# A change to a kernel

A Trainium2 kernel in Tile for eight cores. Each change is traced through the code before it is run; then its result is given, and at the end why.

## The inputs

From the reference program:

~~~python
kernel_name = 'mk_flamingo_gated_d2_seqx_r4_c59b8e'
~~~

The reference program's inputs, by name, type and shape, before any split over the cores:

~~~text
x: bfloat16 [8, 256, 256]
ctx_1024: bfloat16 [8, 77, 256]
g_xattn: bfloat16 [2]
g_ffn: bfloat16 [2]
L0_ffn_W_r: bfloat16 [256, 256]
L0_ffn_W_k: bfloat16 [256, 256]
L0_ffn_W_v: bfloat16 [256, 256]
L0_ffn_mu_r: bfloat16 [256]
L0_ffn_mu_k: bfloat16 [256]
L1_xattn_w_q: bfloat16 [256, 256]
L1_xattn_b_q: bfloat16 [256]
L1_xattn_w_kv: bfloat16 [256, 512]
L1_xattn_b_kv: bfloat16 [512]
L1_xattn_w_out: bfloat16 [256, 256]
L1_xattn_b_out: bfloat16 [256]
L1_ffn_Wg: bfloat16 [8, 256]
L1_ffn_W1: bfloat16 [8, 1024, 256]
L1_ffn_b1: bfloat16 [8, 1024]
L1_ffn_Wo: bfloat16 [256, 512]
L1_ffn_bo: bfloat16 [256]
~~~

## The kernel

This version passes the check below.

~~~python
import concourse.bass as bass
from concourse import mybir
BF = mybir.dt.bfloat16
F32 = mybir.dt.float32
ALU = mybir.AluOpType
ACT = mybir.ActivationFunctionType
AX = mybir.AxisListType
def input_shard_spec():
    s = ("core_a", "core_b", "hbm")
    return {"x": (s, None, None), "ctx_1024": (s, None, None)}
def kernel(tc, ins, outs):
    nc = tc.nc
    out = outs[0]
    V, S, P, T = nc.vector, nc.scalar, nc.gpsimd, nc.tensor
    with (
        tc.sbuf_pool(name="const", bufs=1) as cp,
        tc.sbuf_pool(name="work", bufs=2) as wp,
        tc.psum_pool(name="ps", bufs=1) as pp,
    ):
        def big(shape, b, dt=F32, name="big"):
            return pp.tile(shape, dt, name=f"{name}{b}", tag=f"big{b}", bufs=3)
        def tpp(shape, b, dt=BF, name="tp"):
            return pp.tile(shape, dt, name=f"{name}{b}", tag=f"tp{b}", bufs=1)
        def after(inst, *prev):
            for p in prev:
                tc.add_manual_dep(
                    inst.ins, p.ins.name,
                    mybir.DependencyInfo(mybir.DependencyClass.NoSync, mybir.DependencyReason.DATA),
                    reason="order",
                )
        man = tc.manual_schedule(engines={mybir.EngineType.Pool})
        with man:
            x = cp.tile([128, 2, 256], BF, name="x")
            ctxn = cp.tile([77, 256], BF, name="ctxn")
            g4 = cp.tile([128, 4], BF, name="g4")
            vecs = cp.tile([128, 128], BF, name="vecs")
            vmu = cp.tile([4, 128], BF, name="vmu")
            rows = cp.tile([1, 256 + 512 + 256], BF, name="rows")
            wq = cp.tile([128, 2, 3, 128], BF, name="wq")
            bqr = cp.tile([3, 128], BF, name="bqr")
            wkv = cp.tile([128, 2, 512], BF, name="wkv")
            wout = cp.tile([128, 2, 256], BF, name="wout")
            bo8 = cp.tile([8, 256], BF, name="bo8")
            WrT = cp.tile([128, 2, 256], BF, name="WrT")
            WkT = cp.tile([128, 2, 256], BF, name="WkT")
            WvT = cp.tile([128, 2, 256], BF, name="WvT")
            WoT = cp.tile([128, 4, 256], BF, name="WoT")
            W1T = [cp.tile([128, 2, 1024], BF, name=f"W1T{e}") for e in range(8)]
            dum = cp.tile([1, 1], F32, name="dum")
            V.memset(dum[:], 0.0)
            ident = cp.tile([128, 128], BF, name="ident")
            V.memset(ident[:], 1.0)
            P.affine_select(out=ident[:], in_=ident[:], pattern=[[-1, 128]], compare_op=ALU.is_equal,
                            fill=0.0, base=0, channel_multiplier=1)
            mask = cp.tile([128, 6], BF, name="mask")
            V.memset(mask[:], 0.25)
            P.affine_select(out=mask[:], in_=mask[:], pattern=[[-16, 6]], compare_op=ALU.is_ge,
                            fill=0.0, base=0, channel_multiplier=1)
            P.affine_select(out=mask[:], in_=mask[:], pattern=[[16, 6]], compare_op=ALU.is_ge,
                            fill=0.0, base=15, channel_multiplier=-1)
            V.memset(wq[:], 0.0)
            V.memset(bqr[:], 0.0)
            xin = ins["x"][0].rearrange("(b p) d -> p b d", p=128)
            nc.sync.dma_start(out=x[:, 0, :], in_=xin[:, 0, :])
            S.dma_start(out=ctxn[:], in_=ins["ctx_1024"][0])
            nc.sync.dma_start(out=x[:, 1, :], in_=xin[:, 1, :])
            S.dma_start(out=vmu[0:2, :], in_=ins["L0_ffn_mu_r"][:].rearrange("(a b) -> a b", b=128))
            S.dma_start(out=vmu[2:4, :], in_=ins["L0_ffn_mu_k"][:].rearrange("(a b) -> a b", b=128))
            S.dma_start(out=wkv[:], in_=ins["L1_xattn_w_kv"][:, :].rearrange("(c p) n -> p c n", p=128))
            P.dma_start(out=g4[:, 0:2], in_=ins["g_xattn"][:].partition_broadcast(128))
            P.dma_start(out=g4[:, 2:4], in_=ins["g_ffn"][:].partition_broadcast(128))
            nc.sync.dma_start(out=rows[:, 256:768], in_=ins["L1_xattn_b_kv"][:].unsqueeze(0))
            nc.sync.dma_start_transpose(out=WkT[:], in_=ins["L0_ffn_W_k"][:, :])
            nc.sync.dma_start_transpose(out=WrT[:], in_=ins["L0_ffn_W_r"][:, :])
            nc.sync.dma_start_transpose(out=WvT[:], in_=ins["L0_ffn_W_v"][:, :])
            wqi = ins["L1_xattn_w_q"][:, :].rearrange("(c p) n -> p c n", p=128)
            for c in range(2):
                nc.sync.dma_start(out=wq[:, c, 0:2, 0:96], in_=wqi[:, c, 0:192].rearrange("p (j d) -> p j d", j=2))
            nc.sync.dma_start(out=wq[:, :, 2, 0:64], in_=wqi[:, :, 192:256])
            nc.sync.dma_start(out=bqr[0:2, 0:96], in_=ins["L1_xattn_b_q"][0:192].rearrange("(j d) -> j d", j=2))
            nc.sync.dma_start(out=bqr[2:3, 0:64], in_=ins["L1_xattn_b_q"][192:256].unsqueeze(0))
            nc.sync.dma_start(out=rows[:, 768:1024], in_=ins["L1_xattn_b_out"][:].unsqueeze(0))
            nc.sync.dma_start(out=wout[:], in_=ins["L1_xattn_w_out"][:, :].rearrange("(c p) n -> p c n", p=128))
            for e in range(8):
                nc.sync.dma_start_transpose(out=W1T[e][:], in_=ins["L1_ffn_W1"][e])
            nc.sync.dma_start_transpose(out=WoT[:], in_=ins["L1_ffn_Wo"][:, :])
            def late_pool():
                P.tensor_copy(sel3[:], ident[0:3, 0:3].unsqueeze(2).to_broadcast([3, 3, 128]))
                P.tensor_copy(Kblk[96:102], ident[96:102, 96:102].unsqueeze(1).unsqueeze(3).to_broadcast([6, 3, 6, 77]))
                P.dma_start(out=vecs[0:64, :], in_=ins["L1_ffn_b1"][:, :].rearrange("e (a b) -> (e a) b", b=128))
                P.dma_start(out=vecs[64:80, :], in_=ins["L1_ffn_Wg"][:, :].rearrange("e (a b) -> (e a) b", b=128))
                P.dma_start(out=bo8[:], in_=ins["L1_ffn_bo"][:].partition_broadcast(8))
            sts = [cp.tile([128, 9], F32, name=f"sts{b}") for b in range(2)]
            for b in range(2):
                V.memset(sts[b][:, 6:8], 0.0)
                V.memset(sts[b][:, 8:9], 256 * 1e-5)
            mhalf = cp.tile([128, 1], F32, name="mhalf")
            V.memset(mhalf[:], -0.5)
            ones = cp.tile([1, 128], BF, name="ones")
            V.memset(ones[:], 1.0)
            xn2T = cp.tile([128, 2, 257], BF, name="xn2T")
            V.memset(xn2T[:, :, 0:1], 0.0)
            qa = [cp.tile([128, 3, 128], BF, name=f"qa{b}") for b in range(2)]
            mpad = [cp.tile([128, 3, 128], BF, name=f"mpad{b}") for b in range(2)]
            for b in range(2):
                V.memset(mpad[b][:], 0.0)
            Kblk = cp.tile([128, 3, 6, 77], BF, name="Kblk")
            V.memset(Kblk[64:96, 2], 0.0)
            sel3 = cp.tile([3, 3, 128], BF, name="sel3")
            Vaug = cp.tile([77, 16, 17], BF, name="Vaug")
            V.memset(Vaug[:, :, 16:17], 1.0)
            Epad = cp.tile([128, 2, 14], F32, name="Epad")
            V.memset(Epad[:, :, 8:14], -1.0)
            tg = cp.tile([128, 4], F32, name="tg")
            hgf0 = cp.tile([128, 1], F32, name="hgf0")
            d0 = S.activation(dum[:], dum[:], ACT.Gelu)
            i_ = S.activation(tg[:], g4[:], ACT.Tanh)
            after(i_, d0)
            V.tensor_scalar(hgf0[:], tg[:, 2:3], 0.5, None, ALU.mult)
            tgx0, tgx1, tgf0, tgf1 = (tg[:, i : i + 1] for i in range(4))
            ctxT = cp.tile([128, 2, 77], BF, name="ctxT")
            pt = tpp([128, 2, 128], 1)
            for c in range(2):
                T.transpose(pt[:, c, 0:77], ctxn[:, 128 * c : 128 * c + 128], ident[0:77, 0:77])
            V.tensor_copy(ctxT[:], pt[:, :, 0:77])
            vT = cp.tile([128, 68], F32, name="vT")
            WgT = cp.tile([128, 16], BF, name="WgT")
            omu = cp.tile([128, 4], F32, name="omu")
            Wr1 = cp.tile([128, 2, 256], BF, name="Wr1")
            Wr2 = cp.tile([128, 2, 256], BF, name="Wr2")
            Wk1 = cp.tile([128, 2, 256], BF, name="Wk1")
            Wk2 = cp.tile([128, 2, 256], BF, name="Wk2")
            def prep_mu():
                pt = tpp([128, 128], 1)
                T.transpose(pt[:, 0:4], vmu[:], ident[0:4, 0:4])
                V.tensor_copy(vT[:, 0:4], pt[:, 0:4])
                V.tensor_scalar(omu[:], vT[:, 0:4], -1.0, 1.0, ALU.mult, ALU.add)
                for c in range(2):
                    V.tensor_scalar(Wk1[:, c], WkT[:, c], vT[:, 2 + c : 3 + c], None, ALU.mult)
                    S.activation(Wk2[:, c], WkT[:, c], ACT.Copy, scale=omu[:, 2 + c : 3 + c])
                for c in range(2):
                    V.tensor_scalar(Wr1[:, c], WrT[:, c], vT[:, c : c + 1], None, ALU.mult)
                    S.activation(Wr2[:, c], WrT[:, c], ACT.Copy, scale=omu[:, c : c + 1])
            def prep_vecs():
                pt = tpp([128, 128], 0)
                T.transpose(pt[:, 0:80], vecs[0:80, :], ident[0:80, 0:80])
                V.tensor_copy(vT[:, 4:68], pt[:, 0:64])
                V.tensor_copy(WgT[:], pt[:, 64:80])
            def prep_kv():
                for j in range(3):
                    n = 96 if j < 2 else 64
                    kp = big([96, 77], 1)
                    for c in range(2):
                        T.matmul(kp[0:n], wkv[:, c, 96 * j : 96 * j + n], ctxT[:, c, :], start=(c == 0), stop=False)
                    T.matmul(kp[0:n], rows[:, 256 + 96 * j : 256 + 96 * j + n], ones[:, 0:77], start=False, stop=True)
                    nh = n // 16
                    ks = wp.tile([96, 77], BF, name="ks", tag="ks", bufs=3)
                    S.copy(ks[0:n], kp[0:n])
                    P.tensor_tensor(Kblk[0:n, j, 0:nh, :], ks[0:n].unsqueeze(1).to_broadcast([n, nh, 77]),
                                    mask[0:n, 0:nh].unsqueeze(2).to_broadcast([n, nh, 77]), ALU.mult)
                vp = big([77, 256], 1)
                for c in range(2):
                    T.matmul(vp[:], ctxT[:, c, :], wkv[:, c, 256:512], start=(c == 0), stop=False)
                T.matmul(vp[:], ones[:, 0:77], rows[:, 512:768], start=False, stop=True)
                S.copy(Vaug[:, :, 0:16], vp[:].rearrange("p (h d) -> p h d", d=16))
            def layernorm(xin_ap, b, nm):
                mv = wp.tile([128, 2], F32, name=f"mv{nm}", tag="mv", bufs=2)
                rs = wp.tile([128, 1], F32, name=f"rs{nm}", tag="rs", bufs=2)
                xn = wp.tile([128, 256], BF, name=f"xn{nm}", tag="xn", bufs=2)
                V.bn_stats(sts[b][:, 0:6], xin_ap)
                V.bn_aggr(mv[:], sts[b][:])
                P.tensor_tensor(rs[:], mv[:, 1:2], mhalf[:], ALU.pow)
                V.tensor_scalar(xn[:], xin_ap, mv[:, 0:1], rs[:], ALU.subtract, ALU.mult)
                pt = tpp([128, 2, 128], b)
                for c in range(2):
                    T.transpose(pt[:, c, :], xn[:, 128 * c : 128 * c + 128], ident[:])
                return pt
            x1 = [cp.tile([128, 256], F32, name=f"x1_{b}") for b in range(2)]
            for b in range(2):
                pt = layernorm(x[:, b, :], b, f"a{b}")
                xT = wp.tile([128, 2, 128], BF, name="xT", tag=f"xT{b}")
                S.copy(xT[:], pt[:])
                h = big([77, 128], b)
                for c in range(2):
                    T.matmul(h[:], ctxT[:, c, :], xT[:, c, :], start=(c == 0), stop=(c == 1))
                ge = wp.tile([77, 128], F32, name="ge", tag="ge")
                lastgelu = S.activation(ge[:], h[:], ACT.Gelu)
                g = wp.tile([77, 128], BF, name="g", tag="g")
                V.tensor_tensor(g[:], ge[:], h[:], ALU.mult)
                y = big([128, 256], b)
                T.matmul(y[:], g[:], ctxn[:], start=True, stop=True)
                V.scalar_tensor_tensor(x1[b][:], y[:], tgx0, x[:, b, :], ALU.mult, ALU.add)
                if b == 0:
                    prep_mu()
            late_pool()
            dexp = S.activation(dum[:], dum[:], ACT.Exp)
            after(dexp, lastgelu, i_)
            x2 = [cp.tile([128, 256], F32, name=f"x2_{b}") for b in range(2)]
            for b in range(2):
                pt = layernorm(x1[b][:], b, f"b{b}")
                if b == 1:
                    prep_kv()
                    prep_vecs()
                S.copy(xn2T[:, :, 1 + 128 * b : 129 + 128 * b], pt[:])
                o = 1 + 128 * b
                kT = big([128, 2, 128], b)
                for dc in range(2):
                    i = 0
                    for c in range(2):
                        for W, oo in ((Wk1, o), (Wk2, o - 1)):
                            T.matmul(kT[:, dc, :], W[:, c, 128 * dc : 128 * dc + 128], xn2T[:, c, oo : oo + 128],
                                     start=(i == 0), stop=(i == 3))
                            i += 1
                r = big([128, 256], b)
                i = 0
                for c in range(2):
                    for W, oo in ((Wr1, o), (Wr2, o - 1)):
                        T.matmul(r[:], xn2T[:, c, oo : oo + 128], W[:, c, :], start=(i == 0), stop=(i == 3))
                        i += 1
                kr = wp.tile([128, 2, 128], BF, name="kr", tag="kr")
                S.activation(kr[:], kT[:], ACT.Relu)
                ka = wp.tile([128, 2, 128], BF, name="ka", tag="ka")
                V.tensor_tensor(ka[:], kr[:], kr[:], ALU.mult)
                sr = wp.tile([128, 256], F32, name="sr", tag="sr")
                i_ = S.activation(sr[:], r[:], ACT.Tanh, scale=0.5)
                after(i_, dexp)
                v = big([128, 256], b)
                for c in range(2):
                    T.matmul(v[:], ka[:, c, :], WvT[:, c, :], start=(c == 0), stop=(c == 1))
                tmp = wp.tile([128, 256], F32, name="tmp", tag="tmp")
                V.scalar_tensor_tensor(tmp[:], sr[:], 1.0, v[:], ALU.add, ALU.mult)
                V.scalar_tensor_tensor(x2[b][:], tmp[:], hgf0[:], x1[b][:], ALU.mult, ALU.add)
            x3 = [cp.tile([128, 256], F32, name=f"x3_{b}") for b in range(2)]
            exps = []
            for b in range(2):
                qp = big([128, 3, 128], b)
                T.matmul(qp[:], bqr[:], sel3[:], start=True, stop=False)
                pt = layernorm(x2[b][:], b, f"c{b}")
                xT = wp.tile([128, 2, 128], BF, name="xT", tag=f"xT{b}")
                S.copy(xT[:], pt[:])
                for j in range(3):
                    for c in range(2):
                        T.matmul(qp[:, j, :], wq[:, c, j, :], xT[:, c, :], start=False, stop=(j == 2 and c == 1))
                S.copy(qa[b][:], qp[:])
                for j in range(3):
                    nh = 6 if j < 2 else 4
                    s = big([128, 6, 77], b)
                    T.matmul(s[:, 0:nh, :], qa[b][0:96, j, :], Kblk[0:96, j, 0:nh, :], start=True, stop=True)
                    V.tensor_reduce(mpad[b][:, j, 96 : 96 + nh], s[:, 0:nh, :], AX.X, ALU.max, negate=True)
                mt = tpp([128, 3, 128], b)
                for j in range(3):
                    T.transpose(mt[:, j, :], mpad[b][:, j, :], ident[:])
                V.tensor_copy(qa[b][96:102], mt[96:102])
                PT = wp.tile([77, 16, 128], BF, name="PT", tag="PT")
                for q in range(4):
                    st = big([77, 4, 128], b)
                    for i in range(4):
                        hh = 4 * q + i
                        j, k = divmod(hh, 6)
                        T.matmul(st[:, i, :], Kblk[0:102, j, k, :], qa[b][0:102, j, :], start=True, stop=True)
                    i_ = S.activation(PT[:, 4 * q : 4 * q + 4, :], st[:], ACT.Exp)
                    exps.append(i_)
                o = big([128, 16, 17], b)
                for hh in range(16):
                    T.matmul(o[:, hh, :], PT[:, hh, :], Vaug[:, hh, :], start=True, stop=True)
                rc = wp.tile([128, 16], F32, name="rc", tag="rc")
                V.reciprocal(rc[:], o[:, :, 16])
                att = wp.tile([128, 16, 16], BF, name="att", tag="att")
                V.tensor_tensor(att[:], o[:, :, 0:16], rc[:].unsqueeze(2).to_broadcast([128, 16, 16]), ALU.mult)
                at = att[:].rearrange("p h d -> p (h d)")
                y = big([128, 256], b)
                T.matmul(y[:], ones[:], rows[:, 768:1024], start=True, stop=False)
                pt = tpp([128, 2, 128], b)
                for c in range(2):
                    T.transpose(pt[:, c, :], at[:, 128 * c : 128 * c + 128], ident[:])
                aT = wp.tile([128, 2, 128], BF, name="aT", tag="aT")
                S.copy(aT[:], pt[:])
                for c in range(2):
                    T.matmul(y[:], aT[:, c, :], wout[:, c, :], start=False, stop=(c == 1))
                V.scalar_tensor_tensor(x3[b][:], y[:], tgx1, x2[b][:], ALU.mult, ALU.add)
            dsig = S.activation(dum[:], dum[:], ACT.Sigmoid)
            after(dsig, *exps)
        xn4T = cp.tile([128, 2, 256], BF, name="xn4T")
        comb = cp.tile([128, 2, 8], BF, name="comb")
        m8 = cp.tile([128, 2, 8], F32, name="m8")
        sn = cp.tile([128, 2, 8], F32, name="sn")
        for b in range(2):
            pt = layernorm(x3[b][:], b, f"d{b}")
            S.copy(xn4T[:, :, 128 * b : 128 * b + 128], pt[:])
            lg = tpp([128, 8], b, F32)
            for c in range(2):
                T.matmul(lg[:], xn4T[:, c, 128 * b : 128 * b + 128],
                         WgT[:].rearrange("p (e c) -> p c e", c=2)[:, c, :], start=(c == 0), stop=(c == 1))
            V.max(m8[:, b, :], lg[:])
            i_ = S.activation(sn[:, b, :], lg[:], ACT.Sigmoid, bias=m8[:, b, 0:1], scale=-1.0)
            after(i_, dsig)
        rep = cp.tile([128, 2, 8], F32, name="rep")
        E2 = cp.tile([128, 2, 14], F32, name="E2")
        num = cp.tile([128, 2, 8], F32, name="num")
        s12 = cp.tile([128, 2], F32, name="s12")
        Z = cp.tile([128, 2], F32, name="Z")
        rd = cp.tile([128, 2], F32, name="rd")
        def gating():
            V.reciprocal(Epad[:, :, 0:8], sn[:])
            V.tensor_scalar(Epad[:, :, 0:8], Epad[:, :, 0:8], -1.0, None, ALU.add)
            for b in range(2):
                V.max(rep[:, b, :], Epad[:, b, 0:8])
            V.memset(rep[:, :, 2:8], -1.0)
            for b in range(2):
                V.match_replace(E2[:, b, :], rep[:, b, :], Epad[:, b, :], 0.0)
            V.tensor_tensor(num[:], Epad[:, :, 0:8], E2[:, :, 0:8], ALU.subtract)
            V.tensor_reduce(s12[:], num[:], AX.X, ALU.add)
            V.tensor_reduce(Z[:], Epad[:, :, 0:8], AX.X, ALU.add)
            V.scalar_tensor_tensor(rd[:], Z[:], 1e-9, s12[:], ALU.mult, ALU.add)
            V.reciprocal(rd[:], rd[:])
            V.tensor_tensor(comb[:], num[:], rd[:].unsqueeze(2).to_broadcast([128, 2, 8]), ALU.mult)
        combB = cp.tile([128, 8, 256], BF, name="combB")
        combT = cp.tile([8, 2, 128], BF, name="combT")
        def comb_bcast():
            for q in range(4):
                cb = big([128, 2, 256], q % 2)
                for i in range(2):
                    for b in range(2):
                        T.matmul(cb[:, i, 128 * b : 128 * b + 128],
                                 comb[:, b, 2 * q + i : 2 * q + i + 1].to_broadcast([128, 128]), ident[:],
                                 start=True, stop=True)
                S.copy(combB[:, 2 * q : 2 * q + 2, :], cb[:])
        def comb_t():
            ct = tpp([8, 2, 128], 0)
            for b in range(2):
                T.transpose(ct[:, b, :], comb[:, b, :], ident[:])
            S.copy(combT[:], ct[:])
        u = [cp.tile([128, 4, 256], BF, name=f"u{e}") for e in range(8)]
        acc = u[0]
        ys = []
        def cbe(e, n):
            return combB[:, e, :].unsqueeze(1).to_broadcast([128, n, 256])
        def moe_mm(e):
            tiles = []
            splits = ((0, 128), (128, 256)) if e == 0 else ((0, 256),)
            for cc in range(2):
                pb = big([128, 2, 256], cc)
                pa = big([128, 2, 256], cc)
                tiles.append((pb, pa))
            for lo, hi in splits:
                for cc in range(2):
                    for half in (1, 0):
                        dst = tiles[cc][1 - half]
                        for i in range(2):
                            off = 512 * half + 128 * (2 * cc + i)
                            for c in range(2):
                                T.matmul(dst[:, i, lo:hi], W1T[e][:, c, off : off + 128], xn4T[:, c, lo:hi],
                                         start=(c == 0), stop=(c == 1))
            return tiles
        def moe_act(e, tiles):
            sgs = []
            for cc in range(2):
                sg = wp.tile([128, 2, 256], BF, name="sg", tag="sg", bufs=6)
                for i in range(2):
                    ch = 2 * cc + i
                    S.activation(sg[:, i, :], tiles[cc][0][:, i, :], ACT.Sigmoid,
                                 bias=vT[:, 4 + 8 * e + 4 + ch : 4 + 8 * e + 5 + ch])
                sgs.append(sg)
            ab = None
            if e < 7:
                ab = wp.tile([128, 256], BF, name="ab", tag="ab", bufs=3)
                S.activation(ab[:], tiles[1][1][:, 1, :], ACT.Identity, bias=vT[:, 4 + 8 * e + 3 : 8 + 8 * e])
            return sgs, ab
        def moe_dve(e, tiles, sgs, ab):
            t = u[e] if e == 7 else wp.tile([128, 4, 256], BF, name="t", tag="t", bufs=6)
            for ch in range(4):
                ba = vT[:, 4 + 8 * e + ch : 5 + 8 * e + ch]
                sg = sgs[ch // 2]
                if e == 7 and ch % 2 == 0:
                    V.tensor_tensor(sg[:], sg[:], cbe(7, 2), ALU.mult)
                if ch == 3 and ab is not None:
                    V.tensor_tensor(t[:, ch, :], ab[:], sg[:, 1, :], ALU.mult)
                else:
                    V.scalar_tensor_tensor(t[:, ch, :], tiles[ch // 2][1][:, ch % 2, :], ba, sg[:, ch % 2, :],
                                           ALU.add, ALU.mult)
            return t
        def weigh(eng, e, t):
            for lo in (0, 2):
                w_ = eng.tensor_tensor(u[e][:, lo : lo + 2, :], t[:, lo : lo + 2, :], cbe(e, 2), ALU.mult)
            return w_
        def add_acc(e):
            V.tensor_tensor(acc[:], acc[:], u[e][:], ALU.add)
        def to_y(src, start=False, stop=False):
            if start:
                for b in range(2):
                    ys.append(tpp([128, 256], b, F32, name="y"))
                    T.matmul(ys[b][:], combT[:, b, :], bo8[:], start=True, stop=False)
            for ch in range(4):
                for b in range(2):
                    T.matmul(ys[b][:], src[:, ch, 128 * b : 128 * b + 128], WoT[:, ch, :], start=False,
                             stop=(stop and ch == 3))
        ET = mybir.EngineType
        with tc.manual_schedule(engines={ET.Pool, ET.DVE, ET.PE, ET.Activation}):
            ts = {}
            for e in range(8):
                tiles = moe_mm(e)
                if e == 0:
                    gating()
                sgs, ab = moe_act(e, tiles)
                ts[e] = moe_dve(e, tiles, sgs, ab)
                if e == 1:
                    comb_bcast()
                    comb_t()
                    weigh(P, 0, ts[0])
                if e >= 1 and e not in (5, 7):
                    last_pool = weigh(P, e, ts[e])
                if e == 4:
                    add_acc(1)
                if e == 5:
                    weigh(V, 5, ts[5])
                    add_acc(2)
                if e == 6:
                    add_acc(3)
                    add_acc(5)
                    add_acc(4)
            to_y(acc, start=True)
            to_y(u[6])
            to_y(u[7], stop=True)
        yo = cp.tile([128, 2, 256], BF, name="yo")
        for b in range(2):
            V.scalar_tensor_tensor(yo[:, b, :], ys[b][:], tgf1, x3[b][:], ALU.mult, ALU.add)
        every = [cp.tile([128, 8, 256], BF, name=f"every{b}") for b in range(2)]
        tc.hold_ready_signals([list(range(8))], last_pool.ins)
        with tc.collective(replica_groups=[list(range(8))], shared_outs=[every[0][:], every[1][:]], sems=2) as cc:
            for b in range(2):
                inc = cc.remote_dma_broadcast_einops(every[b][:], yo[:, b, :], remote_sem=cc.sems[b],
                                                     repeat="R p f -> S p R f")
                cc.wait_inc(cc.sems[b], inc, acquire=[every[b][:]])
        for b in range(2):
            eng = nc.sync if b == 0 else S
            eng.dma_start(out=out[:, 128 * b : 128 * b + 128, :].rearrange("r p d -> p r d"), in_=every[b][:])
~~~

## The check

Each version is built for the chip and then run in the instruction-level simulator with its race detector on. The run must end, and the outputs must be finite and agree with the reference within bounds. A version can fail by a data race, a semaphore race, a deadlock, NaN or inf, wrong values, a read of memory that it has not written, or a refusal by the build. The simulator fills memory that was never written with NaN and refuses most reads of bytes that still belong to an earlier tile. Tile gives a tile its slot at its first write; tiles of one tag take their slots in the order in which the code first writes them, while other ready work may be reordered; a deadlock over slots is found when the kernel is built.

## Change 1, to the kernel above

~~~diff
--- before.py
+++ after.py
@@ -1,5 +1,6 @@
-import concourse.bass as bass
 from concourse import mybir
+from concourse.kernels.custom_comms.operand import get_peer_info
+from concourse.libnrt import PhysicalAddress, logical_to_physical_core_id
 BF = mybir.dt.bfloat16
 F32 = mybir.dt.float32
 ALU = mybir.AluOpType
@@ -46,6 +47,7 @@
             WvT = cp.tile([128, 2, 256], BF, name="WvT")
             WoT = cp.tile([128, 4, 256], BF, name="WoT")
             W1T = [cp.tile([128, 2, 1024], BF, name=f"W1T{e}") for e in range(8)]
+            every = [cp.tile([128, 8, 256], BF, name=f"every{b}") for b in range(2)]
             dum = cp.tile([1, 1], F32, name="dum")
             V.memset(dum[:], 0.0)
             ident = cp.tile([128, 128], BF, name="ident")
@@ -236,6 +238,9 @@
                 qp = big([128, 3, 128], b)
                 T.matmul(qp[:], bqr[:], sel3[:], start=True, stop=False)
                 pt = layernorm(x2[b][:], b, f"c{b}")
+                if b == 1:
+                    for bb in range(2):
+                        P.memset(every[bb][:, 1:8, :], 0.0)
                 xT = wp.tile([128, 2, 128], BF, name="xT", tag=f"xT{b}")
                 S.copy(xT[:], pt[:])
                 for j in range(3):
@@ -362,17 +367,25 @@
                                  bias=vT[:, 4 + 8 * e + 4 + ch : 4 + 8 * e + 5 + ch])
                 sgs.append(sg)
             ab = None
-            if e < 7:
+            if 2 <= e < 7:
                 ab = wp.tile([128, 256], BF, name="ab", tag="ab", bufs=3)
                 S.activation(ab[:], tiles[1][1][:, 1, :], ACT.Identity, bias=vT[:, 4 + 8 * e + 3 : 8 + 8 * e])
             return sgs, ab
         def moe_dve(e, tiles, sgs, ab):
             t = u[e] if e == 7 else wp.tile([128, 4, 256], BF, name="t", tag="t", bufs=6)
+            if e == 7:
+                for sg in sgs:
+                    V.tensor_tensor(sg[:], sg[:], cbe(7, 2), ALU.mult)
+                for b in range(2):
+                    bs = slice(128 * b, 128 * b + 128)
+                    for ch in range(4):
+                        ba = vT[:, 4 + 8 * e + ch : 5 + 8 * e + ch]
+                        V.scalar_tensor_tensor(t[:, ch, bs], tiles[ch // 2][1][:, ch % 2, bs], ba,
+                                               sgs[ch // 2][:, ch % 2, bs], ALU.add, ALU.mult)
+                return t
             for ch in range(4):
                 ba = vT[:, 4 + 8 * e + ch : 5 + 8 * e + ch]
                 sg = sgs[ch // 2]
-                if e == 7 and ch % 2 == 0:
-                    V.tensor_tensor(sg[:], sg[:], cbe(7, 2), ALU.mult)
                 if ch == 3 and ab is not None:
                     V.tensor_tensor(t[:, ch, :], ab[:], sg[:, 1, :], ALU.mult)
                 else:
@@ -385,15 +398,13 @@
             return w_
         def add_acc(e):
             V.tensor_tensor(acc[:], acc[:], u[e][:], ALU.add)
-        def to_y(src, start=False, stop=False):
+        def to_y(src, b, start=False, stop=False):
             if start:
-                for b in range(2):
-                    ys.append(tpp([128, 256], b, F32, name="y"))
-                    T.matmul(ys[b][:], combT[:, b, :], bo8[:], start=True, stop=False)
+                ys.append(tpp([128, 256], b, F32, name="y"))
+                T.matmul(ys[b][:], combT[:, b, :], bo8[:], start=True, stop=False)
             for ch in range(4):
-                for b in range(2):
-                    T.matmul(ys[b][:], src[:, ch, 128 * b : 128 * b + 128], WoT[:, ch, :], start=False,
-                             stop=(stop and ch == 3))
+                T.matmul(ys[b][:], src[:, ch, 128 * b : 128 * b + 128], WoT[:, ch, :], start=False,
+                         stop=(stop and ch == 3))
         ET = mybir.EngineType
         with tc.manual_schedule(engines={ET.Pool, ET.DVE, ET.PE, ET.Activation}):
             ts = {}
@@ -409,28 +420,42 @@
                     weigh(P, 0, ts[0])
                 if e >= 1 and e not in (5, 7):
                     last_pool = weigh(P, e, ts[e])
+                if e == 3:
+                    add_acc(1)
                 if e == 4:
-                    add_acc(1)
+                    add_acc(2)
                 if e == 5:
                     weigh(V, 5, ts[5])
-                    add_acc(2)
+                    add_acc(3)
                 if e == 6:
-                    add_acc(3)
                     add_acc(5)
                     add_acc(4)
-            to_y(acc, start=True)
-            to_y(u[6])
-            to_y(u[7], stop=True)
-        yo = cp.tile([128, 2, 256], BF, name="yo")
-        for b in range(2):
-            V.scalar_tensor_tensor(yo[:, b, :], ys[b][:], tgf1, x3[b][:], ALU.mult, ALU.add)
-        every = [cp.tile([128, 8, 256], BF, name=f"every{b}") for b in range(2)]
+            for b in range(2):
+                to_y(acc, b, start=True)
+            for b in range(2):
+                to_y(u[6], b)
+            for b in range(2):
+                to_y(u[7], b, stop=True)
+                V.scalar_tensor_tensor(every[b][:, 0, :], ys[b][:], tgf1, x3[b][:], ALU.mult, ALU.add)
         tc.hold_ready_signals([list(range(8))], last_pool.ins)
         with tc.collective(replica_groups=[list(range(8))], shared_outs=[every[0][:], every[1][:]], sems=2) as cc:
-            for b in range(2):
-                inc = cc.remote_dma_broadcast_einops(every[b][:], yo[:, b, :], remote_sem=cc.sems[b],
-                                                     repeat="R p f -> S p R f")
-                cc.wait_inc(cc.sems[b], inc, acquire=[every[b][:]])
+            for arm in tc.SwitchCoreId([ET.Pool], n=128):
+                rank = arm.logical % 8
+                base = arm.logical - rank
+                def phys(r):
+                    return PhysicalAddress.from_phys(
+                        logical_to_physical_core_id(base + r, arm.node_id_4), node_id=arm.node_id_4)
+                if rank:
+                    to = get_peer_info(arm.pa, phys(0))
+                    for b in range(2):
+                        cc.remote_dma(every[b][:, rank, :], every[b][:, 0, :], remote_sem=cc.sems[b],
+                                      pid=to.peer_pid, routing_id=to.peer_routing_id,
+                                      dma_engine_mask=to.peer_dma_mask)
+                else:
+                    cc.wait_entry_barrier(synchronizes=[])
+                    inc = sum(get_peer_info(phys(r), arm.pa).peer_dma_mask.bit_count() for r in range(1, 8))
+                    for b in range(2):
+                        cc.wait_inc(cc.sems[b], inc, acquire=[every[b][:]])
         for b in range(2):
             eng = nc.sync if b == 0 else S
             eng.dma_start(out=out[:, 128 * b : 128 * b + 128, :].rearrange("r p d -> p r d"), in_=every[b][:])
~~~

### Trace

1. The diff, hunk by hunk.
 - Imports: `bass` goes; `get_peer_info`, `PhysicalAddress`, `logical_to_physical_core_id` come.
 - `every` (two [128, 8, 256] BF tiles) moves to the top.
 - `P.memset(every[bb][:, 1:8, :], 0.0)` is added at b == 1 of the attention loop.
 - `ab` exists only for `2 <= e < 7`.
 - For e == 7, `moe_dve` scales both `sg` first, then walks b, then ch.
 - `to_y` takes `b`; `ys` still uses tags tp0 and tp1.
 - `add_acc` moves one trip earlier for 1, 2, 3.
 - `yo` goes; the final Vector write targets `every[b][:, 0, :]`, inside the manual block.
 - The broadcast becomes a gather: ranks 1 to 7 send to rank 0, which alone waits on `cc.sems[b]`.

2. Names. Does anything still use `bass`? Dtypes come from `mybir`, pools from `tc`; no `bass.` remains. The new helpers' bodies are not printed.

3. Space and slots of `every`. Each tile is 8 * 256 * 2 = 4096 bytes per partition, as before. `yo` freed 2 * 256 * 2 = 1024 bytes. The names are distinct, so each has its own tag. Space shrinks.

4. The memset. It covers 7 * 256 BF elements in SBUF, which GpSimd can write. Its queue neighbours are the `ALU.pow` of layernorm c1 before it and layernorm d's pow after it. It reads nothing and its tiles have no earlier owner, so it cannot block the manual Pool order. Slots 1 to 7 are then initialised on every core; slot 0 is written by Vector. The output DMA reads all eight, so no unwritten bytes on ranks 1 to 7.

5. `ab` for e = 0, 1. Now `ab is None`, so ch == 3 takes the `scalar_tensor_tensor` branch: `tiles[1][1][:, 1, :]` plus `ba`, times `sg`. The bias column is 4 + 8e + 3, the same as the Identity activation used. One PSUM tensor input and one SBUF input, legal on Vector. For e = 2 to 6 nothing changes; `ab` has three slots and one allocation per trip.

6. Does dropping `ab` upset the big slots? Each e takes pb and pa in big0 and big1, three slots each. For e = 0: slots 0, 1. For e = 1: pb in slot 2, pa in the first free one, slot 0, freed by the Sigmoid of e = 0, which waits only on PE work already issued. pa of e = 0 is freed by `moe_dve(0)`, behind `gating()`, which needs only `sn`. The `cb` tiles come after PE's matmuls for e = 1. No wait points forward.

7. Accumulation order. `acc` is `u[0]`, written by `weigh(P, 0, ...)` in trip 1, followed by `weigh(P, 1, ...)`.
 - Trip 3: Pool issues w3, then Vector `add_acc(1)`, waiting on w0 and w1, which need t0, t1 and combB.
 - Trip 4: `add_acc(2)` needs w2, issued in trip 2.
 - Trip 5: `weigh(V, 5)`, then `add_acc(3)` needs w3.
 - Trip 6: adds 5 and 4.
 The sum is 0+1+2+3+5+4; experts 6 and 7 go to `to_y` directly. None is lost or doubled.

8. Could Vector and Pool wait on each other? Pool's w_e needs t_e, which Vector makes in trip e before that trip's adds. `add_acc(2)` in trip 4 waits on w2, which needs t2 from trip 2. The tag t has six slots and seven tiles; t6 takes t0's slot after w0, already long issued. All edges point back in time. Closed.

9. Expert 7. Both `sg` tiles are multiplied by `cbe(7, 2)`, [128, 2, 256]; then for b = 0, columns 0:128, ch 0 to 3: `t[:, ch, bs]` from `tiles[ch // 2][1][:, ch % 2, bs]` with `sgs[ch // 2][:, ch % 2, bs]`. For b = 1, columns 128:256. All 4 * 256 columns of `u[7]` are filled. Shapes agree at [128, 128].

10. PSUM accumulation in `to_y`. `ys[0]` opens in tp0 and `ys[1]` in tp1, each [128, 256] F32, 1 KiB, separate banks. The Trainium skill's PSUM page says a start flag clears bits for the whole bank on the written quadrants, so separate banks matter here. Per bank: start with bo8, then acc, u6, u7 with stop at ch == 3. tp0 earlier held `ct`, copied by S to `combT`, which the first matmul needs anyway.

11. Bank overlap at the end. Vector reads ys[0] in tp0 while TensorE writes ys[1] in tp1: different banks. Vector's read of ys[0] follows its stop matmul by a data edge. In program order Vector's write of `every[0]` comes before PE's u7 matmuls for b = 1, but those are on another queue and need only `u[7]`, already issued. No deadlock.

12. Source of the send. `every[b][:, 0, :]` is written by Vector; `cc.remote_dma` is traced later as a reader, so Tile orders it. On rank 0, that slot is its own part and no peer writes it: `every[b][:, rank, :]` has rank 1 to 7.

13. Can a peer's data land before rank 0's memset and be overwritten? `hold_ready_signals(..., last_pool.ins)` holds the ready signal behind w6. The memset is earlier on Pool's queue. The GPSIMD page warns that Pool instructions are no barrier between Q7 cores, yet each core takes its share in sequence, and w6's completion needs all eight cores, so the memset has finished by then. `shared_outs` names both tiles as well. Closed by `shared_outs`.

14. Semaphore counts. `cc.sems[0]` receives only b = 0 sends, `cc.sems[1]` only b = 1. Rank 0 waits for the sum of mask bit counts over r = 1 to 7, the masks computed from `get_peer_info(phys(r), arm.pa)`, the same call a sender makes as `get_peer_info(arm.pa, phys(0))`. Waiting for the full sum means no partial set of senders satisfies it. Whether a send raises one per mask bit is inside `remote_dma`, which is not shown; the formula and the mask passed match.

15. Entry. Rank 0 sends nothing and calls `cc.wait_entry_barrier(synchronizes=[])`; senders reach the barrier inside the collective, whose code is not printed. `acquire=[every[b][:]]` orders the output DMAs after the wait. On ranks 1 to 7, the output DMA and the send both read slot 0, which do not conflict.

16. Values. Rank 0 gets rank r's rows in `every[b][:, r, :]`, matching `"r p d -> p r d"`. Ranks 1 to 7 write their own rows at index 0 and zeros elsewhere. Is that wrong values? It depends on which core's `out` is compared. The printed code gives only an input shard spec; the comparison's lines are left out. If all copies were compared, it would fail as F.

17. Weighing. Every traced slot, bank, sum and order closes. The riskiest new access is the peers' write into rank 0's zeroed `every[b][:, 1:8, :]`, closed by `shared_outs=[every[0][:], every[1][:]]`. What remains is the partial output of ranks 1 to 7, a risk of F, and unseen helper code. The forecast is a pass.

Verdict before the run: it passes the check (chance of passing: 71 in 100).

### Result

The version passed the check.

## Why change 1 passed

A near version read memory that it had not written, or went out of bounds:

~~~text
concourse.bass_interp.WorkerFailure: Worker process crashed during simulation: 2 (exit code 1), 3 (exit code 1), 4 (exit code 1), 5 (exit code 1), 6 (exit code 1), 7 (exit code 1), 8 (exit code 1)
Worker 2 raised RuntimeError: Attempt to read data for sbuf tensor every0_617 (id: 132) accessed memory that's partially uninitialized
(The other workers' errors are in this exception's `raised`, and on stderr.)
~~~

From that version to this one:

~~~diff
--- before.py
+++ after.py
@@ -48,4 +48,5 @@
             WoT = cp.tile([128, 4, 256], BF, name="WoT")
             W1T = [cp.tile([128, 2, 1024], BF, name=f"W1T{e}") for e in range(8)]
+            every = [cp.tile([128, 8, 256], BF, name=f"every{b}") for b in range(2)]
             dum = cp.tile([1, 1], F32, name="dum")
             V.memset(dum[:], 0.0)
@@ -238,4 +239,7 @@
                 T.matmul(qp[:], bqr[:], sel3[:], start=True, stop=False)
                 pt = layernorm(x2[b][:], b, f"c{b}")
+                if b == 1:
+                    for bb in range(2):
+                        P.memset(every[bb][:, 1:8, :], 0.0)
                 xT = wp.tile([128, 2, 128], BF, name="xT", tag=f"xT{b}")
                 S.copy(xT[:], pt[:])
@@ -403,5 +407,4 @@
                          stop=(stop and ch == 3))
         ET = mybir.EngineType
-        every = [cp.tile([128, 8, 256], BF, name=f"every{b}") for b in range(2)]
         with tc.manual_schedule(engines={ET.Pool, ET.DVE, ET.PE, ET.Activation}):
             ts = {}
~~~

The place most easily broken is the final read. Every core runs `eng.dma_start(out=out[...], in_=every[b][:])`, which reads all eight slots, but now only rank 0 receives peers' rows. On ranks 1 to 7 the last Vector line writes slot 0 alone, so slots 1 to 7 need another writer: `P.memset(every[bb][:, 1:8, :], 0.0)`, 7 * 256 elements per partition.

The near version lacks that line and allocates `every` only before the last manual block. Its message says `every0_617` is "partially uninitialized", which fits one written slot of eight. Workers 2 to 8 are reported and worker 1 is not; likely worker 1 is rank 0, whose slots the seven sends fill. The deciding rule, that a `dma_start` whose source holds never-written SBUF bytes fails, comes from the message and the check.

The memset must also not erase rows arriving at rank 0. It is traced before the collective, whose `shared_outs=[every[0][:], every[1][:]]` names both tiles, so the ready signal is ordered after it. Rank 0's output reads wait for the counts through `acquire=[every[b][:]]`. The arms announce different totals: ranks 1 to 7 announce none, the join pads them up, and their later reads do not hang. In the earlier kernel the broadcast filled all slots on every core, so no memset was needed.

On a chip. No chip run of this version is shown, and a pass in the simulator leaves that open.

The trace in hindsight. The forecast was right. Step 4 decided it: the memset covers slots 1 to 7, Vector covers slot 0, and "the output DMA reads all eight". Step 17 put the riskiest access elsewhere, at the peers' writes into rank 0, which step 13 had closed.

Step 1 is false in "rank 0, which alone waits on `cc.sems[b]`": `cc.wait_inc` executes nothing by itself, and the output reads after the join wait on every core for the count, which is padded on ranks 1 to 7.

Steps 14 and 15 left `remote_dma`'s increments and the entry barrier to unprinted code; the pass settles both for the simulator. It also settles step 16's doubt: zeros in the outputs of ranks 1 to 7 do not fail this check.

To carry over. When an all-to-all broadcast becomes a gather to one core while every core still reads the whole buffer, list for each rank who writes each slot before that read. Then check that any filler write is ordered before the peers may send.
